# A change to a kernel

A Trainium2 kernel in raw Bass. Each change is traced through the code before it is run; then its result is given, and at the end why.

## The kernel

This version passes the check below. Parts that the changes do not touch are left out, as marked.

~~~python
from contextlib import ExitStack
import concourse.bass as bass
from concourse import mybir
F32, I32, U32, BF16 = mybir.dt.float32, mybir.dt.int32, mybir.dt.uint32, mybir.dt.bfloat16
ALU, ACT, AX = mybir.AluOpType, mybir.ActivationFunctionType, mybir.AxisListType
P = 128
EPS = 1e-5
WIN = 128
GT = 4
GE = GT * P
EA_GROUPS = 4
EA_SLOTS = 3
M_SLOTS = 7
Q_SLOTS = 3
M2_SLOTS = 6
AHEAD = 9
SEL_SLOTS = 3
SG = 3
SPAN = 32
EB = SG * P
HALF = GE // 2
NODE_SLOTS = 3
X_GROUPS = 20
X_FIRST = 8
X_BEHIND = {5: 3, 9: 7, 13: 13, 17: 20}
LEAD = 3
COUNT_SETS = 2
ROW_SLOTS = 4
SMALLEST = 1e-20
def ceil_div(a, b):
    return -(-a // b)
def build(nc, x, src_main, src_tail, dst_main, dst_tail, dst, ea_main, ea_tail, W1, b1, g1, be1, W2, b2, g2, be2, W3, b3, out):
    N, NF = x.shape
    EF, E = ea_tail.shape[0], dst.shape[0]
    L = W1.shape[1]
    D2 = W2.shape[0]
    assert NF == P and L == 2 * P and D2 == NF + L + 1
    KC = D2 // P
    GF = E // GE
    TAIL = E - GF * GE
    assert 0 < TAIL <= P and src_main.shape[1] == GF * GT and 2 * EF == P
    NG = GF + 1
    TCOLS = GF * GT + 1
    BN_ = 4 * P
    EW = max(TCOLS, 3 * BN_)
    NH = ceil_div(N, P)
    NPAD = max(N + WIN, NH * P, 12628)
    NB = ceil_div(N, BN_)
    XL = 2
    NXL = ceil_div(NB, XL)
    FULL_S = GF // SG
    NS = FULL_S + 1
    assert GF == SG * FULL_S + 1 and GT * SPAN == P
    GC = ceil_div(GT * NS, P)
    EAU = ceil_div(GF, EA_GROUPS)
    assert NH <= P and KC == 3 and NB >= 2
    XG_OVER = 4
    def block_nodes(b):
        return min(BN_, N - b * BN_)
    def tiles_of(b):
        return [(t, b * BN_ + t * P, min(P, N - b * BN_ - t * P)) for t in range(ceil_div(block_nodes(b), P))]
    def halves(b):
        return ceil_div(len(tiles_of(b)), 2)
    def groups_of(s):
        return range(s * SG, min(NG, (s + 1) * SG))
    def tiles_of_set(s):
        return sum(tiles(g) for g in groups_of(s))
    def tiles(g):
        return GT if g < GF else 1
    def rows(g):
        return P if g < GF else TAIL
    SET_NODES = N * SG * GE
    def first_set(b):
        return max(0, b * BN_ * E // SET_NODES - 2)
    def last_set(b):
        return min(NS, ceil_div((b + 1) * BN_ * E, SET_NODES) + 1) if b < NB - 1 else NS
# ... lines 77 to 79 left out
    LAST = due[-1] + 10
    PRODUCT_STEP = (8, 9, 11, 12, 14, 15, 17, 18, 20)
    ROW_SET = (4, 7, 7)
    FIRST = SG * due[0] - 2
    early_at = [0] + [g for g in range(SG, FIRST) if g % SG == 0 or g % (2 * SG) == 2]
    EARLY = len(early_at)
# ... lines 86 to 102 left out
    P1_d = nc.dram_tensor("P1_d", (N, L), F32, kind="Internal").ap()
    m_d = nc.dram_tensor("m_d", (NG, P, GT * L), F32, kind="Internal").ap()
    range_d = nc.dram_tensor("range_d", (2 * GC, P), F32, kind="Internal").ap()
    with ExitStack() as ctx:
        def sb(name, shape, dt=F32):
            return ctx.enter_context(nc.sbuf_tensor(name, shape, dt))
        def sem(name):
            return ctx.enter_context(nc.semaphore(name))
        sums = sb("sums", [P, 2, NPAD])
# ... lines 112 to 115 left out
        flat = sums[:, :, :].rearrange("p a n -> p (a n)")
# ... lines 117 to 119 left out
        def n1_rows(c, b):
            n, c0 = block_nodes(b), b * BN_
            if c:
                return plane[c][:, c0:c0 + n]
            return sums[:, 0, c0 - BN_:c0 - BN_ + n] if b else spare[:, 0:n]
        taken = [1024 * (M_SLOTS + Q_SLOTS + EA_SLOTS)]
        def early(cols, parts=P):
            a = taken[0]
            taken[0] += cols
            assert taken[0] <= 2 * NPAD
            return flat[0:parts, a:a + cols]
        m_s = [flat[:, 1024 * i:1024 * i + 1024] for i in range(M_SLOTS)]
# ... lines 132 to 138 left out
        idx = late[:, 0:TCOLS].bitcast(I32)
# ... lines 140 to 170 left out
        def m2_of(g):
            return ahead[g] if g < AHEAD else m2_s[(g - AHEAD) % M2_SLOTS]
# ... lines 173 to 196 left out
        bcol = sb("bcol", [P, 1])
        W2s = sb("W2s", [P, 3, D2])
        W3s = sb("W3s", [P, KC, NF])
        W3o_bc, b3_bc = sb("W3o_bc", [P, NF]), sb("b3_bc", [P, NF])
        odd = sb("odd", [P, P])
        odd_col = sb("odd_col", [P, KC, 2 * SPAN - 1])
        odd_sum = sb("odd_sum", [P, 4])
        g2c, be2c, b2c, W2bc = (sb(n, [P, KC + 1]) for n in ("g2c", "be2c", "b2c", "W2bc"))
        W1b_bc = early(L)
        sgn = early(L)
        ln_st = early(24 * NB).rearrange("p (t s) -> p t s", s=6)
        ln_mv = early(8 * NB).rearrange("p (t s) -> p t s", s=2)
        ln_r = early(4 * NB)
        ln_b = early(4 * NB)
        xg_st = early(24).rearrange("p (t s) -> p t s", s=6)
        xg_mv = early(8 * X_GROUPS).rearrange("p (t s) -> p t s", s=2)
        xg_r = early(4 * X_GROUPS)
        xg_b = early(4 * X_GROUPS)
        free = [flat[:, a:a + GE] for a in range(taken[0], 2 * NPAD - GE + 1, GE)] + [spare[:, :]]
        free += [late[:, a:a + GE] for a in range(late_end, late.shape[1] - GE + 1, GE)]
        xg_n = min(len(free), X_GROUPS, GF // 12)
        xg = [free[j].rearrange("p (t f) -> p t f", f=NF) for j in range(xg_n)]
        xg_at = [X_FIRST + j * ((GF - X_FIRST - 2) // xg_n) for j in range(xg_n)]
        xg_no = {g: j for j, g in enumerate(xg_at)}
        scratch = taken[0]
        grp = early(GC * EB)
        grp_f = grp[:, 0:GC * EB].rearrange("p (c e) -> p c e", c=GC)
        grp_i = grp[:, 0:GC * EB].bitcast(I32).rearrange("p (c e) -> p c e", c=GC)
        grp_end, taken[0] = taken[0], scratch
        base_bc = early(GC * P)
        win_bc = early(NS)
        rng_row = early(2 * GC * P, 1)
        win_row = early(3 * NS + 4 + 2 * NB, 1)
        assert max(taken[0], grp_end) <= scratch + (XG_OVER + 1) * GE
        CLEAR = xg_at[min(XG_OVER, xg_n - 1)] + 1
        LOAD, RANGE = CLEAR + 2, CLEAR + 5
        ring = []
        for g in range(NG):
            if g + 2 in xg_no:
                ring.append((True, xg_no[g + 2]))
            ring.append((False, g))
        ring_of = {entry: n for n, entry in enumerate(ring)}
        place_m = {g: ring_of[False, g] % LEAD for g in range(NG)}
        place_T = [ring_of[True, j] % LEAD for j in range(xg_n)]
        TURN = next(g for g in range(RANGE + 2, NG) if place_m[g + 1] == LEAD - 1
                    and not any(h in xg_no for h in range(g - 2, g + 6)))
        SEND, BACK = TURN + 2, TURN + 7
        assert BACK < GF
        COUNT_STEPS = ceil_div(NS, COUNT_SETS)
        COUNT_FIRST = BACK + 1
        COUNT_EVERY = min(4, (NG - 4 - COUNT_FIRST) // (COUNT_STEPS + 1))
        assert COUNT_EVERY >= 1
        count_at = {COUNT_FIRST + COUNT_EVERY * q: q for q in range(COUNT_STEPS + 1)}
        ahead = [flat[:, scratch + 1024 * i:scratch + 1024 * (i + 1)] for i in range(AHEAD)]
        assert scratch + 1024 * AHEAD <= 2 * NPAD and GE == 512
        AHEAD_FROM = (scratch - NPAD) // BN_
        assert AHEAD_FROM >= 1
        ahead_at = {}
        for i in range(AHEAD):
            pieces = [xg_at[j] for j in range(xg_n) if j // 2 == i]
            ahead_at.setdefault(max([SEND + 9] + [a + 2 for a in pieces]), []).append(i)
        assert max(ahead_at) < GF - 2 and min(ahead_at) >= AHEAD + 1
        rng = sb("rng", [P, 2 * GC])
        slot_no = sb("slot_no", [P, 1])
        off_n = sb("off_n", [P, NS])
        base_i = sb("base_i", [1, NS], I32)
        wide = sb("wide", [1, 1])
        wide_i = sb("wide_i", [1, 1], I32)
        a_col = sb("a_col", [P, 2])
        t_col = sb("t_col", [P, 2])
        pick = sb("pick", [P, 2])
        g1_col, be1_col = sb("g1_col", [P, 2]), sb("be1_col", [P, 2])
        bn_col = sb("bn_col", [P, 5, 2])
        MEAN, VAR, SD, RS, SHIFT = range(5)
        cnt_s = sb("cnt_s", [NH, 2, P])
        bn2_st = sb("bn2_st", [P, KC, NB, 6])
        bn2_mv = sb("bn2_mv", [P, KC + 1, 2])
        bn2 = sb("bn2", [P, 4, KC + 1])
        fb_hi, fb_lo, fb_eq = sb("fb_hi", [P, GT]), sb("fb_lo", [P, GT]), sb("fb_eq", [P, GT])
        fb_w, fb_t = sb("fb_w", [P, 1]), sb("fb_t", [P, 1])
        psum = ctx.enter_context(nc.psum_tensor("psum", [P, 8, 512], F32))
        ps_m = [psum[:, i:i + 2, :].rearrange("p a b -> p (a b)") for i in (0, 2, 6)]
        ps_tot, ps_cnt = psum[:, 4, :], psum[:, 5, :]
        ps_near = psum[:, 5, 2 * P:2 * P + COUNT_SETS]
# ... lines 281 to 283 left out
        ps_bc = psum[:, 3, :]
        empty_bank = [3 + b % 3 if b < EARLY else 3 for b in range(NB)]
        ps_empty = [psum[:, i, :] for i in empty_bank]
        ps_odd, ps_bias = psum[:, 6, 0:P], psum[:, 6, 0:KC + 1]
# ... lines 288 to 296 left out
        s_zero = sem("s_zero")
        s_idx, s_xg = sem("s_idx"), sem("s_xg")
        s_xmv, s_xsd, s_xr, s_xh, s_xT, s_xTs = (sem(n) for n in ("s_xmv", "s_xsd", "s_xr", "s_xh", "s_xT", "s_xTs"))
        s_ei0 = sem("s_ei0")
        s_v = sem("s_v")
        s_sgn = sem("s_sgn")
        s_lnmv = sem("s_lnmv")
        s_lnsd = sem("s_lnsd")
        s_lnr = sem("s_lnr")
        s_h = sem("s_h")
        s_hT = sem("s_hT")
        s_hTs = sem("s_hTs")
        s_p1m = sem("s_p1m")
        s_p1 = sem("s_p1")
        s_p1w = [sem(f"s_p1w{i}") for i in range(ROW_SLOTS)]
        s_rng, s_rngT, s_rngs, s_rngw, s_rngl = (sem(n) for n in ("s_rng", "s_rngT", "s_rngs", "s_rngw", "s_rngl"))
        s_flag = sem("s_flag")
        s_gat = [sem(f"s_gat{i}") for i in range(M_SLOTS)]
        s_ea = [sem(f"s_ea{i}") for i in range(EA_SLOTS)]
        s_eam = sem("s_eam")
        s_m = sem("s_m")
        s_q = sem("s_q")
        s_near, s_slots, s_cntmax = sem("s_near"), sem("s_slots"), sem("s_cntmax")
        s_cnt = sem("s_cnt")
        s_st = sem("s_st")
        s_pick, s_half, s_tot, s_fin = sem("s_pick"), sem("s_half"), sem("s_tot"), sem("s_fin")
        s_eat = sem("s_eat")
        s_mw = [sem(f"s_mw{i}") for i in range(M_SLOTS)]
        s_var = sem("s_var")
        s_sd = sem("s_sd")
        s_abs = sem("s_abs")
        s_diag = sem("s_diag")
        s_cnts = sem("s_cnts")
        s_tcol = sem("s_tcol")
        s_pad = sem("s_pad")
        s_w2 = sem("s_w2")
        s_biasm = sem("s_biasm")
        s_b2 = sem("s_b2")
# ... lines 335 to 371 left out
        def row_tiles_dma(eng, dram, sbuf, b, to_sbuf, done):
            n = block_nodes(b)
            full = n // P
            parts = []
            if full:
                parts.append((dram[b * BN_:b * BN_ + full * P, :].rearrange("(t p) f -> p t f", p=P), sbuf[:, 0:full, :]))
            if n % P:
                parts.append((dram[b * BN_ + full * P:b * BN_ + n, :], sbuf[0:n % P, full, :]))
            for d, s in parts:
                eng.dma_start(s if to_sbuf else d, d if to_sbuf else s).then_inc(done, 16)
            return len(parts)
        def row_parts(b):
            n = block_nodes(b)
            return (1 if n // P else 0) + (1 if n % P else 0)
        def windows_free(eng):
            for s in range(M_SLOTS):
                eng.wait_ge(s_mw[s], 16 * len(range(s, NG, M_SLOTS)))
            eng.wait_ge(s_st, NG)
            eng.wait_ge(s_eam, NG)
            eng.wait_ge(s_ahead, 16 * AHEAD)
        def full_and_rest(b):
            tl = tiles_of(b)
            full = sum(1 for q in tl if q[2] == P)
            return ([(0, full, P)] if full else []) + [(q[0], 1, q[2]) for q in tl if q[2] < P]
        def slot_count(b, per, slots=2):
            return 16 * sum(per(i) for i in range(b % slots, b + 1, slots))
        def table_written(eng):
            for b in range(max(0, NB - ROW_SLOTS), NB):
                eng.wait_ge(s_p1w[b % ROW_SLOTS], slot_count(b, row_parts, ROW_SLOTS))
# ... lines 401 to 403 left out
        def _(sp):
# ... lines 405 to 417 left out
            def load_indices():
                sp.wait_ge(s_ei0, 2)
                sp.dma_start(idx[0:TAIL, TCOLS - 1:], src_tail).then_inc(s_ei, 16)
                sp.dma_start(dst_hi_i[:, 0:TCOLS - 1], dst_main).then_inc(s_ei, 16)
                sp.dma_start(dst_hi_i[0:TAIL, TCOLS - 1:], dst_tail).then_inc(s_ei, 16)
            def load_ranges():
                for c in range(GC):
                    n = min(P, GT * FULL_S - c * P)
                    if n > 0:
                        sp.dma_start(grp_i[0:n, c, :], dst[c * EB * P:(c * P + n) * EB].rearrange("(g e) -> g e", e=EB)).then_inc(s_grp, 16)
                for k in range(GT):
                    row = GT * FULL_S + k
                    end = E if k == GT - 1 else FULL_S * SG * GE + (k + 1) * P
                    sp.dma_start(grp_i[row % P:row % P + 1, row // P, :],
                                 dst[end - EB:end].rearrange("(g e) -> g e", g=1)).then_inc(s_grp, 16)
            def load_ea(u):
                if u >= EA_SLOTS:
                    sp.wait_ge(s_eam, EA_GROUPS * (u - EA_SLOTS + 1))
                a = u * EA_GROUPS * HALF
                n = min(EA_GROUPS * HALF, GF * HALF - a)
                sp.dma_start(ea_s[u % EA_SLOTS][:, 0:n], ea_main[:, a:a + n]).then_inc(s_ea[u % EA_SLOTS], 16)
            for b in range(NB):
                sp.wait_ge(s_p1, b + 1)
                row_tiles_dma(sp, P1_d, p1_s[b % ROW_SLOTS], b, False, s_p1w[b % ROW_SLOTS])
                if b == 0:
                    load_indices()
                    sp.dma_start(ea_t[:, :], ea_tail).then_inc(s_eat, 16)
                for u in range(min(EA_SLOTS, EAU)):
                    if b == min(XL + u, NB - 1):
                        load_ea(u)
            for g in range(NG):
                u = g // EA_GROUPS + 1
                if g % EA_GROUPS == EA_GROUPS - 1 and u + EA_SLOTS - 1 < EAU:
                    load_ea(u + EA_SLOTS - 1)
                sp.wait_ge(s_m, g + 1)
                r, w = rows(g), tiles(g) * L
                sp.dma_start(m_d[g, 0:r, 0:w], m_s[g % M_SLOTS][0:r, 0:w]).then_inc(s_mw[g % M_SLOTS], 16)
                if g == LOAD:
                    sp.wait_ge(s_clear, 1)
                    load_ranges()
                if g == SEND:
                    sp.wait_ge(s_rngs, 1)
                    sp.dma_start(range_d, rngT[:, :]).then_inc(s_rngw, 16)
                if g == SEND + 2:
                    sp.wait_ge(s_rngw, 16)
                    sp.dma_start(base_bc[:, :], range_d[0:GC, :].rearrange("c p -> (c p)").partition_broadcast(P)).then_inc(s_rngl, 16)
                    sp.dma_start(rng_row[:, :], range_d.rearrange("(a c) p -> a (c p)", a=1)).then_inc(s_rngl, 16)
                for i in ahead_at.get(g, []):
                    sp.wait_ge(s_flag, 1)
                    sp.wait_ge(s_mw[i % M_SLOTS], 16 * (i // M_SLOTS + 1))
                    sp.dma_start(ahead[i], m_d[i, :, :]).then_inc(s_ahead, 16)
            sp.wait_ge(s_m, NG)
            sp.wait_ge(s_cnt, COUNT_STEPS + 1)
            sp.wait_ge(s_eam, NG)
            for s in range(M_SLOTS):
                sp.wait_ge(s_mw[s], 16 * len(range(s, NG, M_SLOTS)))
            sp.wait_ge(s_flag, 1)
            flag = sp.alloc_register("wide_sp")
            sp.load(flag, wide_i[0:1, 0:1])
            with sp.If_eq(flag, 0):
                for g in range(AHEAD, NG):
                    if g >= AHEAD + M2_SLOTS:
                        sp.wait_ge(s_l1, g - M2_SLOTS + 1)
                    r, w = rows(g), tiles(g) * L
                    sp.dma_start(m2_of(g)[0:r, 0:w], m_d[g, 0:r, 0:w]).then_inc(s_ml[(g - AHEAD) % M2_SLOTS], 16)
            with sp.Else():
                with sp.Fori(0, GF) as g:
                    sp.wait_ge(fb_free, g + 1)
                    sp.dma_start(fb_m_s, m_d[bass.ds(g, 1), :, :].rearrange("g p w -> p (g w)")).then_inc(fb_ld, 16)
                sp.wait_ge(fb_free, GF + 1)
                sp.dma_start(fb_m_s[0:TAIL, 0:L], m_d[GF, 0:TAIL, 0:L]).then_inc(fb_ld, 16)
# ... lines 489 to 500 left out
        def _(pool):
            pool.memset(idx[:, TCOLS - 1:], 0).then_inc(s_ei0, 1)
            pool.memset(dst_hi_i[:, TCOLS - 1:], 0).then_inc(s_ei0, 1)
            pool.memset(W1c[0:EF, L:], 0.0).then_inc(s_zero, 1)
# ... lines 505 to 517 left out
            pool.affine_select(out=ident[:, :], in_=ident[:, :], compare_op=ALU.not_equal, fill=1.0, base=0,
                               pattern=[[-1, P]], channel_multiplier=1).then_inc(s_const, 1)
            pool.wait_ge(s_idx, 16)
            for j, g in enumerate(xg_at):
                if j in X_BEHIND:
                    pool.wait_ge(s_hT, min(X_BEHIND[j], NB))
                for k in range(GT):
                    pool.indirect_dma_start(
                        out=xg[j][:, k, :], out_offset=None, in_=x,
                        in_offset=bass.IndirectOffsetOnAxis(ap=idx[:, GT * g + k:GT * g + k + 1].bitcast(U32), axis=0),
                    ).then_inc(s_xg, 16)
            pool.wait_ge(s_const, 8)
            for k in range(GT):
                if k:
                    pool.wait_ge(s_slotno, k)
                pool.iota(slot_no[k * SPAN:(k + 1) * SPAN, :], pattern=[[1, 1]], base=0, channel_multiplier=1,
                          allow_small_or_imprecise_dtypes=True).then_inc(s_slotno, 1)
            pool.wait_ge(s_slotno, GT)
            pool.memset(pick[:, :], 0.0).then_inc(s_pick, 1)
            pool.wait_ge(s_pick, 1)
            for i in range(4):
                pool.memset(pick[32 * i:32 * i + 1, i // 2:i // 2 + 1], 1.0 / E).then_inc(s_pick, 1)
            pool.wait_ge(s_ei, 48)
            table_written(pool)
            for g in range(NG):
                if g in xg_no:
                    continue
                s, r = g % M_SLOTS, rows(g)
                if g >= M_SLOTS:
                    pool.wait_ge(s_mw[s], 16 * (g // M_SLOTS))
                    pool.wait_ge(s_st, g - M_SLOTS + 1)
                for k in range(tiles(g)):
                    pool.indirect_dma_start(
                        out=m_s[s][0:r, k * L:(k + 1) * L], out_offset=None, in_=P1_d,
                        in_offset=bass.IndirectOffsetOnAxis(ap=idx[0:r, GT * g + k:GT * g + k + 1].bitcast(U32), axis=0),
                    ).then_inc(s_gat[s], 16)
            def scale(b):
                n, c0 = block_nodes(b), b * BN_
                pool.wait_ge(s_scale, b + 1)
                v = sums[:, :, c0:c0 + n]
                pool.tensor_tensor(v, v, scale_bc[:, 0:n].unsqueeze(1).to_broadcast([P, 2, n]), ALU.mult).then_inc(s_n0, 1)
            pool.wait_ge(s_flag, 1)
            flag = pool.alloc_register("wide_pool")
            pool.wait_ge(s_pick, 5)
            pool.wait_ge(s_m, NG)
            pool.wait_ge(s_cnt, COUNT_STEPS + 1)
            pool.wait_ge(s_eam, NG)
            pool.load(flag, wide_i[0:1, 0:1])
            with pool.If_eq(flag, 0):
                for s in range(LAST):
# ... lines 568 to 584 left out
        def _(act):
            act.dma_start(idx[:, 0:TCOLS - 1], src_main).then_inc(s_idx, 16)
            with nc.allow_non_contiguous_dma(reason="a few hundred parameters, once"):
                for v, c in ((g2, g2c), (be2, be2c), (b2, b2c), (W2[NF, :], W2bc)):
# ... lines 589 to 593 left out
            def chunk_tiles(c):
                return 4 * XL * c, min(4 * NB, 4 * XL * (c + 1))
            def ln_sqrt(c):
                a, z = chunk_tiles(c)
                act.wait_ge(s_lnmv, c + 1)
                act.activation(ln_r[:, a:z], ln_mv[:, a:z, 1], ACT.Sqrt, bias=eps[:, 0:1]).then_inc(s_lnsd, 1)
            def h_rows(b):
                if b >= ROW_SLOTS:
                    act.wait_ge(s_hT, b - ROW_SLOTS + 1)
                for t, a, r in tiles_of(b):
                    i = 4 * b + t
                    ins = act.activation(h_row[b % ROW_SLOTS][0:r, t, :], x_all[0:r, i, :], ACT.Relu,
                                         bias=ln_b[0:r, i:i + 1], scale=ln_r[0:r, i:i + 1])
                ins.then_inc(s_h, 1)
            def hT_copy(b):
                n = block_nodes(b)
                act.wait_ge(s_hT, b + 1)
                act.activation(hT[b][:, 0:n], psum[:, 6 + b % 2, 0:n], ACT.Copy).then_inc(s_hTs, 1)
# ... lines 612 to 623 left out
            for g in range(NG):
                r, w = rows(g), tiles(g) * L
                act.wait_ge(s_m, g + 1)
                if g >= Q_SLOTS:
                    act.wait_ge(s_st, g - Q_SLOTS + 1)
                act.activation(q_s[g % Q_SLOTS][0:r, 0:w], m_s[g % M_SLOTS][0:r, 0:w], ACT.Square).then_inc(s_q, 1)
                if g + 8 in xg_no:
                    j = xg_no[g + 8]
# ... lines 632 to 648 left out
            def init_block(b, after=0):
                n, c0 = block_nodes(b), b * BN_
                if after:
                    act.wait_ge(s_l1, after)
                act.wait_ge(s_empty, b + 1)
                act.wait_ge(s_tcol, 1)
                for h in range(2):
                    ins = act.activation(sums[:, h, c0:c0 + n], ps_empty[b][:, 0:n], ACT.Copy, scale=t_col[:, h:h + 1])
                ins.then_inc(s_init, 1)
            def scale_rows(b):
                n = block_nodes(b)
                act.wait_ge(s_inv, sum(halves(i) for i in range(b + 1)))
                if b:
                    act.wait_ge(s_n0, b)
                act.activation(scale_bc[:, 0:n], ps_bc[:, 0:n], ACT.Copy).then_inc(s_scale, 1)
            def node_rows(b, c):
                n, c0 = block_nodes(b), b * BN_
                act.wait_ge(s_n1, KC * b + (KC if c else 1))
                if c:
                    act.wait_ge(s_oddacc, b + 1)
                act.wait_ge(s_b2, 1)
                act.activation(n1_rows(c, b), ps_n[(KC * b + c) % 2][:, 0:n], ACT.Identity, bias=b2c[:, c:c + 1]).then_inc(s_n1s, 1)
            def copy_odd():
                act.wait_ge(s_oddacc, NB)
                act.activation(odd_row[:, :], ps_odd, ACT.Copy).then_inc(s_oddrow, 1)
# ... lines 674 to 679 left out
                def place_slots(s):
                    if s >= 2:
                        act.wait_ge(s_place, s - 1)
                    act.activation(dist[:, s % 2, :], iota[:, 0:WIN], ACT.Abs, bias=off_n[:, s:s + 1]).then_inc(s_dist, 1)
                    act.wait_ge(s_dist, s + 1)
                    if s >= 3:
                        act.wait_ge(s_seg, s - 2)
                    act.activation(place[:, s % 3, :], dist[:, s % 2, :], ACT.Relu,
                                   bias=ones[:, 0:1], scale=-1.0).then_inc(s_place, 1)
                def select_slots(s):
                    v = sel[:, s % SEL_SLOTS, 0:tiles_of_set(s), :]
                    act.wait_ge(s_diff, s + 1)
                    act.activation(v, v, ACT.Abs).then_inc(s_far, 1)
                    act.wait_ge(s_far, s + 1)
                    act.activation(v, v, ACT.Relu, bias=ones[:, 0:1], scale=-1.0).then_inc(s_sel, 1)
# ... lines 695 to 737 left out
        def _(dve):
            steps = [0]
            def step(ins):
                steps[0] += 1
                ins.then_inc(s_v, 1)
                dve.wait_ge(s_v, steps[0])
            dve.wait_ge(s_const, 8)
            def ln_stats(c):
                lo, hi = c * XL, min(NB, c * XL + XL)
                dve.wait_ge(s_x[c], 16 * x_parts[c])
                tl = [(4 * b + t, r) for b in range(lo, hi) for t, _, r in tiles_of(b)]
                for i, r in tl:
                    ins = dve.bn_stats(ln_st[0:r, i, :], x_all[0:r, i, :])
                step(ins)
                for i, r in tl:
                    ins = dve.bn_aggr(ln_mv[0:r, i, :], ln_st[0:r, i, :])
                ins.then_inc(s_lnmv, 1)
            def ln_scale(c):
                a, z = 4 * XL * c, min(4 * NB, 4 * XL * (c + 1))
                dve.wait_ge(s_lnsd, c + 1)
                step(dve.reciprocal(ln_r[:, a:z], ln_r[:, a:z]))
                dve.scalar_tensor_tensor(ln_b[:, a:z], ln_mv[:, a:z, 0], -1.0, ln_r[:, a:z],
                                         ALU.mult, ALU.mult).then_inc(s_lnr, 1)
# ... lines 761 to 789 left out
            def split_destinations():
                dve.wait_ge(s_ei, 48)
                dve.tensor_copy(dst_f[:, :], dst_hi_i[:, :])
                step(dve.tensor_scalar(dst_lo_i[:, :], dst_hi_i[:, :], P - 1, None, ALU.bitwise_and))
                step(dve.tensor_scalar(dst_hi_i[:, :], dst_hi_i[:, :], P.bit_length() - 1, None,
                                       ALU.logical_shift_right))
                dve.tensor_copy(dst_hi, dst_hi_i[:, :])
                step(dve.tensor_copy(dst_lo, dst_lo_i[:, :]))
            def clear_ranges():
                dve.memset(grp_i, 0).then_inc(s_clear, 1)
            def group_destinations():
                dve.wait_ge(s_grp, 16 * (ceil_div(GT * FULL_S, P) + GT))
                step(dve.tensor_copy(grp_f, grp_i))
            def group_range():
                step(dve.tensor_reduce(rng[:, 0:GC], grp_f, AX.X, ALU.min))
                dve.tensor_reduce(rng[:, GC:], grp_f, AX.X, ALU.max).then_inc(s_rng, 1)
            def node_bias():
                dve.wait_ge(s_w, 16 * W_LOADS)
                dve.wait_ge(s_wp, 16 * COLUMN_LOADS)
                dve.scalar_tensor_tensor(b2c[:, :], W2bc[:, :], bcol[:, 0:1], b2c[:, :], ALU.mult, ALU.add).then_inc(s_sgn, 1)
                step(dve.scalar_tensor_tensor(g1_col[:, :], g1_col[:, :], -1.0, g1_col[:, :], ALU.mult, ALU.max))
                step(dve.tensor_scalar(g1_col[:, :], g1_col[:, :], SMALLEST, None, ALU.max))
                step(dve.reciprocal(bn_col[:, SHIFT, :], g1_col[:, :]))
                dve.tensor_tensor(bn_col[:, SHIFT, :], be1_col[:, :], bn_col[:, SHIFT, :], ALU.mult).then_inc(s_abs, 1)
# ... lines 814 to 831 left out
            def turned_ranges():
                dve.wait_ge(s_rngT, 1)
                dve.tensor_copy(rngT[:, :], psum[0:2 * GC, 7, 0:P]).then_inc(s_rngs, 1)
# ... lines 835 to 884 left out
            def sets_of(q):
                return range(q * COUNT_SETS, min(NS, (q + 1) * COUNT_SETS))
            def count_rows(q):
# ... lines 888 to 894 left out
                if q < COUNT_STEPS:
                    a, n = sets_of(q)[0] * SG * GT, sum(tiles_of_set(s) for s in sets_of(q))
                    dve.tensor_tensor(near[:, 0:n, :], dst_f[:, a:a + n].unsqueeze(2).to_broadcast([P, n, SPAN]),
                                            iota[:, 0:SPAN].unsqueeze(1).to_broadcast([P, n, SPAN]), ALU.is_equal)
                if q == 0:
                    ins = dve.memset(ps_near, 0.0)
                else:
                    dve.wait_ge(s_slots, q)
                    dve.memset(ps_near, 0.0)
                    for i, s in enumerate(u):
                        ins = dve.tensor_scalar(slot_col[:, i, :], iota[:, :], slot_lo[:, s:s + 1], slot_cnt[:, i:i + 1],
                                                ALU.is_equal, ALU.mult)
                ins.then_inc(s_near, 1)
            def gathered_stats(j):
                dve.wait_ge(s_xg, 16 * GT * xg_n)
                for k in range(GT):
                    ins = dve.bn_stats(xg_st[:, k, :], xg[j][:, k, :])
                step(ins)
                for k in range(GT):
                    ins = dve.bn_aggr(xg_mv[:, 4 * j + k, :], xg_st[:, k, :])
                ins.then_inc(s_xmv, 1)
            def gathered_scale(j):
                r = xg_r[:, 4 * j:4 * j + 4]
                dve.wait_ge(s_xsd, j + 1)
                step(dve.reciprocal(r, r))
                dve.scalar_tensor_tensor(xg_b[:, 4 * j:4 * j + 4], xg_mv[:, 4 * j:4 * j + 4, 0], -1.0, r,
                                         ALU.mult, ALU.mult).then_inc(s_xr, 1)
            def gathered_before(g):
                return 16 * sum(tiles(i) for i in range(g % M_SLOTS, g + 1, M_SLOTS) if i not in xg_no)
            for g in range(NG):
                s, r, w = g % M_SLOTS, rows(g), tiles(g) * L
                dve.wait_ge(s_eam, g + 1)
                if g in xg_no:
                    if g >= M_SLOTS:
                        dve.wait_ge(s_mw[s], 16 * (g // M_SLOTS))
                        dve.wait_ge(s_st, g - M_SLOTS + 1)
                    dve.tensor_tensor(m_s[s].rearrange("p (t f) -> p t f", f=L), ps_m[place_m[g]].rearrange("p (t f) -> p t f", f=L),
                                      b1_bc.unsqueeze(1).to_broadcast([P, GT, L]), ALU.add).then_inc(s_m, 1)
                else:
                    dve.wait_ge(s_gat[s], gathered_before(g))
                    dve.tensor_tensor(m_s[s][0:r, 0:w], ps_m[place_m[g]][0:r, 0:w], m_s[s][0:r, 0:w], ALU.add).then_inc(s_m, 1)
                if g in ranges:
                    ranges[g]()
                if g in count_at:
                    count_rows(count_at[g])
                if g + 8 in xg_no:
                    gathered_stats(xg_no[g + 8])
                if g + 7 in xg_no:
                    gathered_scale(xg_no[g + 7])
            def use_counts(time):
                dve.tensor_scalar(cnt_s[:, 1, :], ps_cnt[0:NH, 0:P], 1.0, None, ALU.max).then_inc(s_cntmax, 1)
                dve.wait_ge(s_cntmax, time)
                dve.tensor_scalar(cnt_s[:, 0, :], ps_cnt[0:NH, 0:P], 0.5, None, ALU.is_lt)
                dve.reciprocal(cnt_s[:, 1, :], cnt_s[:, 1, :]).then_inc(s_cnts, 1)
            dve.wait_ge(s_cnt, COUNT_STEPS + 1)
            use_counts(1)
            dve.wait_ge(s_st, NG)
            dve.tensor_copy(totals, ps_tot[:, 0:L]).then_inc(s_half, 1)
            dve.wait_ge(s_half, 1)
            dve.tensor_tensor(totals, totals, ps_tot[:, L:], ALU.add).then_inc(s_tot, 1)
            flag = dve.alloc_register("wide_dve")
            dve.load(flag, wide_i[0:1, 0:1])
            dve.wait_ge(s_fin, 1)
            dve.wait_ge(s_abs, 1)
# ... lines 959 to 972 left out
            def clip(slot, r, nt):
                v = slot[0:r, 0:nt * L].rearrange("p (k f) -> p k f", f=L)
                return dve.tensor_tensor(v, v, ps_T[0:r, :].unsqueeze(1).to_broadcast([r, nt, L]), ALU.max)
            def columns():
                for h in range(2):
                    ins = dve.tensor_scalar(W2s[:, 1 + h, :], W2s[:, 1 + h, :], a_col[:, h:h + 1], None, ALU.mult)
                ins.then_inc(s_w2, 1)
                dve.wait_ge(s_w2, 1)
                dve.tensor_copy(odd_col[:, :, SPAN - 1:SPAN], W2s[:, :, KC * P:]).then_inc(s_oddw, 1)
            def shift_bias():
                dve.wait_ge(s_biasm, 1)
                dve.tensor_tensor(b2c[:, :], b2c[:, :], ps_bias, ALU.subtract).then_inc(s_b2, 1)
            def clear_pad():
                windows_free(dve)
                dve.memset(sums[:, :, N:max(N + WIN, NH * P)], 0.0).then_inc(s_pad, 1)
                dve.wait_ge(s_pad, 1)
            def statistics(b, c):
                n, c0 = block_nodes(b), b * BN_
                dve.wait_ge(s_n1s, KC * b + c + 1)
                dve.bn_stats(bn2_st[:, c, b, :], n1_rows(c, b)).then_inc(s_bst, 1)
            def aggregate():
                dve.wait_ge(s_bst, KC * NB)
                for c in range(KC):
                    dve.bn_aggr(bn2_mv[:, c, :], bn2_st[:, c, :, :].rearrange("p b s -> p (b s)"))
            with dve.If_eq(flag, 0):
                def add_window(s):
                    at = dve.value_load(base_i[0:1, s:s + 1], min_val=0, max_val=N - 1)
                    dve.wait_ge(s_init, 1 + max(b for b in range(NB) if first_set(b) <= s))
                    dve.wait_ge(s_seg, s + 1)
                    if s:
                        dve.wait_ge(s_add, s)
                    win = sums[:, :, bass.ds(at, WIN)]
                    dve.tensor_tensor(win, win, ps_seg.rearrange("p (h w) -> p h w", h=2), ALU.add).then_inc(s_add, 1)
                for g in range(SG * LAST):
                    if g < NG:
                        if g < AHEAD:
                            dve.wait_ge(s_ahead, 16 * AHEAD)
                        else:
                            dve.wait_ge(s_ml[(g - AHEAD) % M2_SLOTS], 16 * ((g - AHEAD) // M2_SLOTS + 1))
                        clip(m2_of(g), rows(g), tiles(g)).then_inc(s_r, 1)
                    if g == 1:
                        columns()
                    if g == 4:
                        shift_bias()
                    if g == AHEAD + 2:
                        dve.wait_ge(s_l1, AHEAD)
                        clear_pad()
                    if g % SG == 0 and 2 <= g // SG <= NS + 1:
# ... lines 1021 to 1024 left out
            with dve.Else():
                def count(g, r, nt, first):
                    if first is None:
                        dve.tensor_copy(fb_hi[0:r, 0:nt], dst_hi[0:r, TCOLS - 1:]).then_inc(fb_dst, 1)
                        dve.tensor_copy(fb_lo[0:r, 0:nt], dst_lo[0:r, TCOLS - 1:]).then_inc(fb_dst, 1)
                    else:
                        dve.tensor_copy(fb_hi[:, :], dst_hi[:, bass.ds(g * GT, GT)]).then_inc(fb_dst, 1)
                        dve.tensor_copy(fb_lo[:, :], dst_lo[:, bass.ds(g * GT, GT)]).then_inc(fb_dst, 1)
                    dve.wait_ge(fb_dst, (g + 1) * 2)
                    for k in range(nt):
                        dve.tensor_scalar(fb_hot_hi[0:r, k, 0:NH], iota_b[0:r, 0:NH], fb_hi[0:r, k:k + 1], None, ALU.is_equal)
                        ins = dve.tensor_scalar(fb_hot_lo[0:r, k, :], iota_b[0:r, :], fb_lo[0:r, k:k + 1], None, ALU.is_equal)
                    ins.then_inc(fb_hot, 1)
# ... lines 1038 to 1044 left out
                def group(g, r, nt, first):
# ... lines 1046 to 1050 left out
                    else:
                        dve.tensor_copy(fb_hi[:, :], dst_hi[:, bass.ds(g * GT, GT)]).then_inc(fb_m, 1)
                        dve.tensor_copy(fb_lo[:, :], dst_lo[:, bass.ds(g * GT, GT)]).then_inc(fb_m, 1)
                    dve.memset(fb_w[:, :], 0.0).then_inc(fb_m, 1)
                    dve.wait_ge(fb_m, (g + 1) * 4)
                    dve.tensor_copy(fb_t[:, :], fb_w[:, :])
                    with dve.Fori(0, NH) as w:
# ... lines 1058 to 1064 left out
                        ins.then_inc(fb_s, 1)
                        dve.tensor_scalar(fb_w[:, :], fb_w[:, :], 1.0, None, ALU.add).then_inc(fb_wc, 1)
                        dve.wait_ge(fb_wc, i + 1)
                        dve.wait_ge(fb_pe, i + 1)
                        win = sums[:, :, bass.ds(w * P, P)]
                        dve.tensor_tensor(win, win, psum[:, 0, 0:2 * P].rearrange("p (h w) -> p h w", h=2),
                                          ALU.add).then_inc(fb_add, 1)
                        dve.wait_ge(fb_add, i + 1)
                    dve.memset(fb_t[:, :], 0.0).then_inc(fb_free, 1)
# ... lines 1074 to 1090 left out
            dve.tensor_reduce(odd_sum[:, 1:2], odd_col[:, :, :].rearrange("p k c -> p (k c)")[:, 0:P],
                              AX.X, ALU.add).then_inc(s_odd, 1)
            dve.wait_ge(s_oddm, 1)
            step(dve.tensor_scalar(odd_sum[:, 2:4], psum[:, 3, 0:2], 1.0 / N, None, ALU.mult))
# ... lines 1095 to 1125 left out
        def _(pe):
            pe.wait_ge(s_const, 8)
            pe.wait_ge(s_sgn, 1)
            def turn(b):
                pe.wait_ge(s_h, b + 1)
                if b >= 2:
                    pe.wait_ge(s_hTs, b - 1)
                for t, _, r in tiles_of(b):
                    ins = pe.transpose(psum[:, 6 + b % 2, t * P:t * P + r], h_row[b % ROW_SLOTS][0:r, t, :], ident[0:r, 0:r])
                ins.then_inc(s_hT, 1)
            def table(b):
                pe.wait_ge(s_hTs, b + 1)
                if b >= 2:
                    pe.wait_ge(s_p1, b - 1)
                for t, _, r in tiles_of(b):
                    ins = pe.matmul(ps_m[b % 2][0:r, t * L:(t + 1) * L], hT[b][:, t * P:t * P + r], W1a[:, :],
                                    start=True, stop=True)
                ins.then_inc(s_p1m, 1)
# ... lines 1144 to 1149 left out
            def stats(g):
# ... lines 1151 to 1158 left out
                else:
                    pe.matmul(ps_tot[0:32, 0:L], ones[0:r, 0:32], m[0:r, 0:L], start=False, stop=True, skip_group_check=True)
                    ins = pe.matmul(ps_tot[64:96, 0:L], ones[0:r, 0:32], q[0:r, 0:L], start=False, stop=True, skip_group_check=True)
                ins.then_inc(s_st, 1)
            def sets_of(q):
                return range(q * COUNT_SETS, min(NS, (q + 1) * COUNT_SETS))
# ... lines 1165 to 1179 left out
            def buffer_free(entry):
                if ring_of[entry] >= LEAD:
                    gathered, i = ring[ring_of[entry] - LEAD]
                    pe.wait_ge(s_xTs if gathered else s_m, i + 1)
            def turn_gathered(j):
                buffer_free((True, j))
                pe.wait_ge(s_xh, j + 1)
                for k in range(GT):
                    ins = pe.transpose(ps_m[place_T[j]][:, k * P:(k + 1) * P], xg[j][:, k, :], ident[:, :])
                ins.then_inc(s_xT, 1)
            pe.wait_ge(s_hTs, NB)
            pe.wait_ge(s_sgn, 2)
            for g in range(NG):
# ... lines 1193 to 1198 left out
                if g < GF:
                    if g % EA_GROUPS == 0:
                        pe.wait_ge(s_ea[u % EA_SLOTS], 16 * (u // EA_SLOTS + 1))
                    if g in xg_no:
                        pe.wait_ge(s_xTs, xg_no[g] + 1)
                    ea = ea_s[u % EA_SLOTS][:, (g % EA_GROUPS) * HALF:(g % EA_GROUPS + 1) * HALF]
                    for i in range(2):
# ... lines 1206 to 1227 left out
            pe.wait_ge(s_pick, 5)
            pe.wait_ge(s_m, NG)
            for h in range(2):
                ins = pe.matmul(ps_fin[:, h, :], totals[:, h * P:(h + 1) * P], pick[:, :], start=True, stop=True)
# ... lines 1232 to 1236 left out
            def window(nt, r, slot, sel_k, width, bank_ap, done):
                for k in range(nt):
                    for h in range(2):
                        ins = pe.matmul(bank_ap[:, h * width:(h + 1) * width],
                                        slot[0:r, k * L + h * P:k * L + (h + 1) * P], sel_k(k)[0:r, :],
                                        start=(k == 0 and h == 0), stop=(k == nt - 1), skip_group_check=True)
                ins.then_inc(done, 1)
            def node_bias():
                pe.wait_ge(s_w2, 1)
                for c in range(KC + 1):
                    for h in range(2):
                        w = W2s[:, 1 + h, c * P:(c + 1) * P] if c < KC else W2s[:, 1 + h, KC * P:].to_broadcast([P, P])
                        ins = pe.matmul(ps_bias[:, c:c + 1], w, t_col[:, h:h + 1], start=(h == 0), stop=(h == 1))
                ins.then_inc(s_biasm, 1)
            def spread(out, row, b, t0, nt):
                for t, _, r in tiles_of(b)[t0:t0 + nt]:
                    ins = pe.matmul(out[:, t * P:t * P + r], ident[0:NH, 4 * b + t:4 * b + t + 1].to_broadcast([NH, P]),
                                    row[:, 0:r], start=True, stop=True)
                return ins
            def empty_nodes(b, scaled):
                pe.wait_ge(s_cnts, 1)
                taken_by = [i for i in range(b) if empty_bank[i] == empty_bank[b]]
                if taken_by:
                    pe.wait_ge(s_init, taken_by[-1] + 1)
                if scaled:
                    pe.wait_ge(s_scale, scaled)
                spread(ps_empty[b], cnt_s[:, 0, :], b, 0, 4).then_inc(s_empty, 1)
            def inverse_counts(b, h, started):
                pe.wait_ge(s_init, started)
                if b:
                    pe.wait_ge(s_scale, b)
                spread(ps_bc, cnt_s[:, 1, :], b, 2 * h, 2).then_inc(s_inv, 1)
            def odd_rows(b, k):
                pe.wait_ge(s_oddw, 1)
                pe.wait_ge(s_b2, 1)
                if k:
                    pe.wait_ge(s_n0, b + 1)
                v = (nodes, plane[0], plane[1])[k]
                for t, a, r in tiles_of(b):
                    ins = pe.matmul(ps_odd[t * SPAN:(t + 1) * SPAN, 0:r], odd_col[:, k, SPAN - 1 - b:2 * SPAN - 1 - b],
                                    v[:, a:a + r], start=(b == 0 and k == 0), stop=(b == NB - 1 and k == KC - 1),
                                    skip_group_check=True)
                if k == KC - 1:
                    ins.then_inc(s_oddacc, 1)
# ... lines 1281 to 1312 left out
                def node_sums(s):
                    pe.wait_ge(s_slot, s + 1)
                    pe.wait_ge(s_place, s + 1)
                    if s:
                        pe.wait_ge(s_add, s)
                    for h in range(2):
                        ins = pe.matmul(ps_seg[:, h * WIN:(h + 1) * WIN], slot_s[:, s % 2, h * P:(h + 1) * P],
                                        place[:, s % 3, :], start=True, stop=True)
                    ins.then_inc(s_seg, 1)
# ... lines 1322 to 1339 left out
                def count(g, r, nt, first, last):
                    pe.wait_ge(fb_hot, g + 1)
                    for k in range(nt):
                        ins = pe.matmul(ps_cnt[0:NH, 0:P], fb_hot_hi[0:r, k, 0:NH], fb_hot_lo[0:r, k, :],
                                        start=(first and k == 0), stop=last, skip_group_check=True)
                    ins.then_inc(fb_cnt, 1)
# ... lines 1346 to 1373 left out
            for b in range(NB):
                pe.wait_ge(s_r2, b + 2 if b else 1)
                if b >= 4:
                    pe.wait_ge(s_o, b - 3)
# ... lines 1378 to 1384 left out
def kernel(x, src, dst, edge_attr_64, L0_gnn_u, L0_gnn_W1, L0_gnn_b1, L0_gnn_g1, L0_gnn_be1, L0_gnn_W2,
# ... lines 1386 to 1391 left out
    def spread(v):
        whole = full // (SG * GE) * (SG * GE)
        w = v[:whole].reshape((-1, GT, SG, P) + v.shape[1:]).swapaxes(1, 2).reshape((whole,) + v.shape[1:])
        return np.concatenate([w, v[whole:full]])
    def columns(v):
        return np.ascontiguousarray(spread(v).reshape(-1, P).T), np.ascontiguousarray(v[full:].reshape(-1, 1))
# ... lines 1398 to 1411 left out
    aps = {k: nc.dram_tensor(f"in_{k}", v.shape, mybir.dt.from_np(v.dtype), kind="ExternalInput").ap()
           for k, v in arrays.items()}
    o = nc.dram_tensor("out", arrays["x"].shape, F32, kind="ExternalOutput").ap()
# ... lines 1415 to 1418 left out
~~~

## The check

Each version is built for the chip and then run in the instruction-level simulator with its race detector on. The run must end, and the outputs must be finite and agree with the reference within bounds. A version can fail by a data race, a semaphore race, a deadlock, NaN or inf, wrong values, a read of memory that it has not written, or a refusal by the build. The simulator fills memory that was never written with NaN and refuses most reads of bytes that still belong to an earlier tile.

## Change 1, to the kernel above

~~~diff
--- before.py
+++ after.py
@@ -24,6 +24,8 @@
 X_FIRST = 8
 X_BEHIND = {5: 3, 9: 7, 13: 13, 17: 20}
 LEAD = 3
+ROWS_FROM = 2
+ROW_GROUPS = 86
 COUNT_SETS = 2
 ROW_SLOTS = 4
 SMALLEST = 1e-20
@@ -212,6 +214,7 @@
         xg_mv = early(8 * X_GROUPS).rearrange("p (t s) -> p t s", s=2)
         xg_r = early(4 * X_GROUPS)
         xg_b = early(4 * X_GROUPS)
+        by_row = early((GT - 1) * L)
         free = [flat[:, a:a + GE] for a in range(taken[0], 2 * NPAD - GE + 1, GE)] + [spare[:, :]]
         free += [late[:, a:a + GE] for a in range(late_end, late.shape[1] - GE + 1, GE)]
         xg_n = min(len(free), X_GROUPS, GF // 12)
@@ -256,6 +259,10 @@
             pieces = [xg_at[j] for j in range(xg_n) if j // 2 == i]
             ahead_at.setdefault(max([SEND + 9] + [a + 2 for a in pieces]), []).append(i)
         assert max(ahead_at) < GF - 2 and min(ahead_at) >= AHEAD + 1
+        ROWS_EVERY = ROW_GROUPS + 5
+        by_row_at = [g for g in range(ROWS_FROM + ROWS_EVERY - 2, GF, ROWS_EVERY)]
+        by_row_no = {g: i for i, g in enumerate(by_row_at)}
+        assert not any(g in xg_no for g in by_row_at)
         rng = sb("rng", [P, 2 * GC])
         slot_no = sb("slot_no", [P, 1])
         off_n = sb("off_n", [P, NS])
@@ -313,6 +320,7 @@
         s_flag = sem("s_flag")
         s_gat = [sem(f"s_gat{i}") for i in range(M_SLOTS)]
         s_ea = [sem(f"s_ea{i}") for i in range(EA_SLOTS)]
+        s_row = [sem(f"s_row{i}") for i in range(len(by_row_at))]
         s_eam = sem("s_eam")
         s_m = sem("s_m")
         s_q = sem("s_q")
@@ -445,6 +453,16 @@
                 for u in range(min(EA_SLOTS, EAU)):
                     if b == min(XL + u, NB - 1):
                         load_ea(u)
+            rows_of_x = [sp.alloc_register(f"row{k}") for k in range(GT)]
+            def load_rows(i, n):
+                c = GT * by_row_at[i]
+                for p in range(P * n // ROW_GROUPS, P * (n + 1) // ROW_GROUPS):
+                    sp.load(rows_of_x, idx[p:p + 1, c:c + GT])
+                    for k in range(1, GT):
+                        row = sp.snap(rows_of_x[k], min_val=0, max_val=N - 1)
+                        sp.dma_start(by_row[p:p + 1, (k - 1) * L:k * L], P1_d[bass.ds(row, 1), :]).then_inc(s_row[i], 16)
+            sp.wait_ge(s_idx, 16)
+            table_written(sp)
             for g in range(NG):
                 u = g // EA_GROUPS + 1
                 if g % EA_GROUPS == EA_GROUPS - 1 and u + EA_SLOTS - 1 < EAU:
@@ -462,6 +480,9 @@
                     sp.wait_ge(s_rngw, 16)
                     sp.dma_start(base_bc[:, :], range_d[0:GC, :].rearrange("c p -> (c p)").partition_broadcast(P)).then_inc(s_rngl, 16)
                     sp.dma_start(rng_row[:, :], range_d.rearrange("(a c) p -> a (c p)", a=1)).then_inc(s_rngl, 16)
+                i, n = divmod(g - ROWS_FROM, ROWS_EVERY)
+                if 0 <= i < len(by_row_at) and n < ROW_GROUPS:
+                    load_rows(i, n)
                 for i in ahead_at.get(g, []):
                     sp.wait_ge(s_flag, 1)
                     sp.wait_ge(s_mw[i % M_SLOTS], 16 * (i // M_SLOTS + 1))
@@ -546,7 +567,7 @@
                 if g >= M_SLOTS:
                     pool.wait_ge(s_mw[s], 16 * (g // M_SLOTS))
                     pool.wait_ge(s_st, g - M_SLOTS + 1)
-                for k in range(tiles(g)):
+                for k in range(1 if g in by_row_no else tiles(g)):
                     pool.indirect_dma_start(
                         out=m_s[s][0:r, k * L:(k + 1) * L], out_offset=None, in_=P1_d,
                         in_offset=bass.IndirectOffsetOnAxis(ap=idx[0:r, GT * g + k:GT * g + k + 1].bitcast(U32), axis=0),
@@ -920,7 +941,7 @@
                 dve.scalar_tensor_tensor(xg_b[:, 4 * j:4 * j + 4], xg_mv[:, 4 * j:4 * j + 4, 0], -1.0, r,
                                          ALU.mult, ALU.mult).then_inc(s_xr, 1)
             def gathered_before(g):
-                return 16 * sum(tiles(i) for i in range(g % M_SLOTS, g + 1, M_SLOTS) if i not in xg_no)
+                return 16 * sum(1 if i in by_row_no else tiles(i) for i in range(g % M_SLOTS, g + 1, M_SLOTS) if i not in xg_no)
             for g in range(NG):
                 s, r, w = g % M_SLOTS, rows(g), tiles(g) * L
                 dve.wait_ge(s_eam, g + 1)
@@ -932,7 +953,14 @@
                                       b1_bc.unsqueeze(1).to_broadcast([P, GT, L]), ALU.add).then_inc(s_m, 1)
                 else:
                     dve.wait_ge(s_gat[s], gathered_before(g))
-                    dve.tensor_tensor(m_s[s][0:r, 0:w], ps_m[place_m[g]][0:r, 0:w], m_s[s][0:r, 0:w], ALU.add).then_inc(s_m, 1)
+                    if g in by_row_no:
+                        dve.tensor_tensor(m_s[s][:, 0:L], ps_m[place_m[g]][:, 0:L], m_s[s][:, 0:L], ALU.add)
+                        dve.wait_ge(s_mw[s], 16 * (g // M_SLOTS))
+                        dve.wait_ge(s_st, g - M_SLOTS + 1)
+                        dve.wait_ge(s_row[by_row_no[g]], 16 * P * (GT - 1))
+                        dve.tensor_tensor(m_s[s][:, L:], ps_m[place_m[g]][:, L:], by_row, ALU.add).then_inc(s_m, 1)
+                    else:
+                        dve.tensor_tensor(m_s[s][0:r, 0:w], ps_m[place_m[g]][0:r, 0:w], m_s[s][0:r, 0:w], ALU.add).then_inc(s_m, 1)
                 if g in ranges:
                     ranges[g]()
                 if g in count_at:
~~~

### Trace

**1. Hunks in order.**
- Constants `ROWS_FROM = 2` and `ROW_GROUPS = 86` are added.
- `by_row = early((GT - 1) * L)` takes 768 fp32 columns of `flat`. `free`, `scratch`, `xg` and `ahead` move up by 768, and `xg_n` may fall.
- `ROWS_EVERY = 91`, `by_row_at` and `by_row_no` are added, with an assert against `xg_no`.
- One semaphore `s_row[i]` per chosen group.
- SP gets `load_rows`, GT registers, and waits on `s_idx` and the table writes. It is called once per group, 86 groups per chosen group.
- Pool gathers only k = 0 for chosen groups.
- DVE changes the `s_gat` count and splits the add in two.

**2. Which groups, and do all rows arrive?** `range(2 + 91 - 2, GF, 91)` gives 91, 182, 273 and so on below GF. `divmod(g - 2, 91)`: g = 0 gives i = -1, skipped. g = 2 gives (0, 0), g = 87 gives (0, 85), g = 88 to 92 give n = 86 to 90, idle. g = 93 gives (1, 0).
Partitions run from `P * n // 86` to `P * (n + 1) // 86`: n = 0 gives 0..0, n = 1 gives 1..1 (256//86 = 2), n = 43 gives 64..64 (5632//86 = 65), n = 85 gives 126..127. The ranges abut, so 0..127 are each covered once. Each partition issues three DMAs: 128 * 3 * 16 = 6144, equal to `16 * P * (GT - 1)`.

**3. Are the right rows put in the right place?** `idx[p:p + 1, c:c + GT]` with `c = GT * by_row_at[i]` loads the four indices of one partition. Register k = 1..3 picks a P1_d row of 256 fp32, stored at `(k - 1) * L`. The old gather used column `GT * g + k` and target `k * L`. The DVE reads `by_row` against `ps_m[...][:, L:]` and writes `m_s[s][:, L:]`, both 768 wide. The correspondence holds. Chosen g is below GF, so all 128 rows are full and the tail column is never read.

**4. Is `idx` and P1_d ready for SP?** `idx[:, 0:TCOLS - 1]` is written by the ACT DMA that increments `s_idx` by 16, and `sp.wait_ge(s_idx, 16)` precedes. P1_d is written by SP's own DMAs. Queue order does not order completion, as the Trainium skill's DMA page says, but `table_written(sp)` waits the last count of all four `s_p1w` semaphores. Both reads are ordered. The register is turned into a value with `sp.snap`, with bounds 0..N-1, and reloaded only after the three DMAs have been issued.

**5. Can the next load overwrite `by_row` while DVE reads it?** The load for i = 1 begins at g = 93, after `sp.wait_ge(s_m, 94)`. The DVE's read at g = 91 carries the increment that makes `s_m` 92. So every refill follows the read. In the first round, the region is new, and writing starts after `s_m` reaches 3.

**6. Could the split starve someone?** The DVE at g = 91 waits for DMAs issued at the latest in SP's g = 87 trip, which needs only `s_m` 88. SP's own loop never waits for group 91 before that. The range loads and `ahead` waits on that path (`s_clear`, `s_rngs`, `s_flag`) were already there and belong to earlier DVE steps. A range step that fell between 88 and 91 would still need only lower groups. No cycle appears.

**7. Slot reuse of `m_s`.** For g = 91, s = 0. The k = 0 gather follows Pool's waits on `s_mw[0]` 16 * 13 and `s_st` 85, so the first add is safe through `s_gat`. Columns L: are no longer written by Pool; DVE has waits of its own: `s_mw[s]` 208 (groups 0, 7, ..., 84 are 13 writes) and `s_st` 85 both stand before the second add. ACT's Square read of group 84 is covered if `stats` waits for `s_q`; that part is left out. It is the same pair as in the `xg_no` branch, which also writes without a gather.
The first add has no increment; the second, later on the same in-order VectorE queue, carries `s_m`. The skill calls this queue strict FIFO, and the instructions touch disjoint columns, so `s_m` covers both.

**8. Counts of `s_gat`.** At slot 0, up to g = 91, Pool issues tiles for non-`xg` groups and 1 for g = 91. `gathered_before` sums the same choices. Both use `by_row_no`, so later counts agree too.

**9. PSUM and operand legality.** The second add reads `ps_m` columns 256..1023, spanning two banks, as the old add did over 0..1023; only one input is PSUM. PE refills that buffer after `s_m`, so the bank is not shared in time. The row DMA is a plain HBM to SBUF fp32 copy on SP with a contiguous 1 KiB run, and no cast.

**10. Does the layout still fit?** With NB near 20, `taken` before is 13312 + 512 + 40*20 + 24 + 320 = 14968. With `by_row` it is 15736. `ahead` ends at 15736 + 9216 = 24952, against 2 * 12628 = 25256. At NB = 25 it ends at 25152, still inside. Hidden `early` calls cannot be ruled out, but the margin is some hundreds of columns at NB = 20.
Flat `free` slots fall from 20 to 18 at NB = 20; `spare` and `late` remainders may then be taken for `xg[18]` and `xg[19]`. `spare` is printed elsewhere only in `n1_rows`, long after. Its definition is left out. `ahead` still covers `xg` 0..17 in pairs, since both start at `scratch`.

**11. Later owners of `by_row`'s bytes.** They are in the h = 1 half, columns about 2340..3107, which `init_block` writes later. `AHEAD_FROM` rises from 4 to 6, so blocks 4 and 5 may no longer wait for `ahead`. Block 5 ends at column 3071, below `scratch - NPAD` = 3108, so it touches only `by_row`, whose last read is before `s_m` NG. ACT's group loop waits for that.

**12. The assert on `xg_at`.** GF is not printed. The `XG_OVER` assert bounds NS near 148, so GF is at most about 440. For GF = 313 the step is 15 and 8 + 15j never equals 91, 182 or 273. Other sizes are possible, so a refusal is not excluded.

**13. Weighing.** No fault follows from the printed lines. The riskiest access is the refill of `by_row`, closed by `sp.wait_ge(s_m, g + 1)`. The remaining doubt is in moved `xg` places, the assert, and the builder's acceptance of a list load and thousands of snaps. The forecast is a pass.

Verdict before the run: it passes the check (chance of passing: 77 in 100).

### Result

The version passed the check. It also gave the right result on a Trainium2 chip.

## Why change 1 passed

A near version failed with a data race:

~~~text
RaceCondition: Single-core race (core 0)
READ(sums) without proper synchronization with prior op WRITE(sums) that updates s_row3 to 5584, but this READ only waited on s_row3 >= 0. The prior op is SDMA packets on HWDGE queue of SP (qSPDynamicHW) engines 0 (#2034 on engine 0).
Prior Instruction I-9085 :  SP DMACopy out=[dt.float32@sums_set+2954080:[[25256, 1], [1, 256]], R64[SP_bcreg0_lo:SP_bcreg0_hi]] in=[dt.float32@P1_d_set:R[SP_tmp_9083][[256, 1], [1, 256]], R64[SP_bcreg0_lo:SP_bcreg0_hi]] queue=qSPDynamicHW mode=Copy oob_is_err=True cce_op=AluOpType.bypass single_packet=False ant_dge_precooked=True  update:S[s_row3]+=16
[cut]
~~~

From that version to this one:

~~~diff
--- before.py
+++ after.py
@@ -215,4 +215,5 @@
         xg_r = early(4 * X_GROUPS)
         xg_b = early(4 * X_GROUPS)
+        by_row = early((GT - 1) * L)
         free = [flat[:, a:a + GE] for a in range(taken[0], 2 * NPAD - GE + 1, GE)] + [spare[:, :]]
         free += [late[:, a:a + GE] for a in range(late_end, late.shape[1] - GE + 1, GE)]
@@ -259,6 +260,4 @@
             ahead_at.setdefault(max([SEND + 9] + [a + 2 for a in pieces]), []).append(i)
         assert max(ahead_at) < GF - 2 and min(ahead_at) >= AHEAD + 1
-        by_row = flat[:, scratch + 1024 * AHEAD:scratch + 1024 * AHEAD + (GT - 1) * L]
-        assert scratch + 1024 * AHEAD + (GT - 1) * L <= 2 * NPAD
         ROWS_EVERY = ROW_GROUPS + 5
         by_row_at = [g for g in range(ROWS_FROM + ROWS_EVERY - 2, GF, ROWS_EVERY)]
@@ -461,5 +460,5 @@
                     sp.load(rows_of_x, idx[p:p + 1, c:c + GT])
                     for k in range(1, GT):
-                        row = bass.RuntimeValue.of_register_unchecked(rows_of_x[k], min_val=0, max_val=N - 1)
+                        row = sp.snap(rows_of_x[k], min_val=0, max_val=N - 1)
                         sp.dma_start(by_row[p:p + 1, (k - 1) * L:k * L], P1_d[bass.ds(row, 1), :]).then_inc(s_row[i], 16)
             sp.wait_ge(s_idx, 16)
~~~

The easiest place to break was the address of `by_row`, because SP refills it through most of the group loop. In this version `by_row = early((GT - 1) * L)` stands before `free` and `scratch` are formed, so neither `xg` nor `ahead` shares its bytes.

The near version placed it at `flat[:, scratch + 1024 * AHEAD:...]`. The message gives offset 2954080 with row 25256: partition 116, column 24384. The value 5584 is 16 * 349, the k = 1 row of partition 116. So `scratch` was 24384 - 9216 = 15168, which the printed `early` sizes give for NB = 25. `free` then held 19 flat slices, the last at 15168 + 18 * 512 = 24384: `xg[18]` overlapped `by_row`. The unnamed READ is likely an access to `xg[18]` before DVE's wait on `s_row3`, which fits "only waited on s_row3 >= 0". Nothing orders the SP write that the message names with it.

Now `by_row` is 15168..15935, and flat `xg` and `ahead` start at 15936 and end at 25152, within 25256. Refill is kept apart from DVE's read by `sp.wait_ge(s_m, g + 1)`. The deciding rule, disjoint bytes for live data, comes from the code and the message. The change from `of_register_unchecked` to `sp.snap` does not explain this message.

The trace in hindsight. Steps 5 and 10 decided it: refill order and layout. Step 10 did not say that taking `by_row` ahead of `free` is what keeps it off `xg[18]`.

Step 10 guesses "With NB near 20", and its sums for that size are right, but the guess is not: the message's address fits NB = 25 and 15168, so the spare margin is 104 columns, not "some hundreds". Its other figure, an end at 25152 for NB = 25, is the one that holds. Flat `free` slots fall from 19 to 18. Step 11's "columns about 2340..3107" is therefore 2540..3307; its AHEAD_FROM values 4 and 6 stand.

With NB = 25, the match at 15168 leaves no room for hidden `early` columns before `scratch`; NB itself is not printed. The pass settles the assert, the list load and the snaps for the build. Step 7 rested on left-out `stats`, step 10 on left-out `spare`, and step 12 on a guessed GF; `s_row3` shows GF above 364.

To carry over. When a change adds a long-lived buffer to a hand-carved SBUF region, compute its column range and compare it with every view cut from the same region, including slices made from leftover space.
